# Cross attention with running softmax over 8192 keys, then token layers

A Trainium2 kernel in raw Bass, and a series of changes to it. Each change is traced through the code, then its result is given.

The printed part runs cross attention in 32 steps, eight key chunks by four head groups, each step covering eight key blocks. The tensor engine makes scores into two PSUM buffers, the scalar engine writes their exponentials into a four-slot ring `probs`, and the tensor engine weighs them with `V` into `numer`. Row maxima for the following step come from `MX` products in two ring banks, which the vector engine reduces and turns into a shift row and a difference `drop`, whose exponential the scalar engine takes as the rescale factor `alpha`. Pool rescales `acc` and `den` and sums most blocks into `psum`; the PSUM tile `side` is shared by the denominator sums and the key and value projections. Counting semaphores order the engines, several of them with an initial increment that stands for a step before the first.

## The inputs

The reference program's inputs, by name, type and shape:

~~~text
x: float32 [1, 512, 512]
ctx_1024: float32 [1, 8192, 512]
L0_xattn_Wq: float32 [512, 512]
L0_xattn_bq: float32 [512]
L0_xattn_Wk: float32 [512, 512]
L0_xattn_bk: float32 [512]
L0_xattn_Wv: float32 [512, 512]
L0_xattn_bv: float32 [512]
L0_xattn_Wo: float32 [512, 512]
L0_xattn_bo: float32 [512]
L0_attn_w_qkv: float32 [512, 1536]
L0_attn_proj_matrix: float32 [16, 32, 128]
L0_attn_w_out: float32 [512, 512]
L0_attn_b_out: float32 [512]
L0_ffn_W1: float32 [2048, 512]
L0_ffn_b1: float32 [2048]
L0_ffn_W2: float32 [512, 2048]
L0_ffn_b2: float32 [512]
~~~

## The kernel

This version passes the check below. Parts that the changes do not touch are left out, as marked.

~~~python
from contextlib import ExitStack
import concourse.bass as bass
from concourse import mybir
F32 = mybir.dt.float32
F16 = mybir.dt.float16
BF16 = mybir.dt.bfloat16
ALU = mybir.AluOpType
ACT = mybir.ActivationFunctionType
AXX = mybir.AxisListType.X
RMAX = bass.bass_isa.ReduceOp.max
P = 128
E = 512
S = 512
KEYS = 8192
H = 16
D = E // H
HG = P // D
G = H // HG
KC = E // P
QT = S // P
CH = 1024
NCH = KEYS // CH
KB = CH // P
HALF = CH // 512
STEPS = NCH * G
PAIR = 2 * G
ROWS = 3 * D
SHIFT_UNIT = 64.0
SCALE = float(D) ** -0.5
FEAT = 128
FF = 2048
FT = FF // P
MAGIC = 1.5 * 2.0 ** 23
EPS = 1e-5
MX = [("MX", j, qt, kk) for j in range(HG) for qt in range(QT) for kk in range(HALF)]
PLAN = [MX[0:5], MX[5:10], MX[10:15], MX[15:20], MX[20:24], MX[24:28], MX[28:32], [("MB",)]]
SIDE = [("DN", 0), ("KP", 0), ("KP", 1), ("VP", 0), ("VP", 1)]
MX_END = 6
POOL_BLOCKS = 6
RING_P = 4
PER_STEP = sum(len(x) for x in PLAN)
FIRST = ([("KP0", m, h) for m in range(2) for h in range(HALF)]
         + [("XT", kc) for kc in range(KC)]
         + [("QP", g) for g in range(G)]
         + [("VP0", b) for b in range(KB)]
         + MX + [("MB",)])
BASE = len(FIRST)
def step_items(n):
    return PLAN if n + 1 < STEPS else [[] for row in PLAN]
def side_items(n):
    keep = {"DN": True, "KP": n + 2 < STEPS, "VP": n // G + 1 < NCH}
    return [x for x in SIDE if keep[x[0]]]
def first_item(n):
    return BASE + sum(len(r) for m in range(n) for r in step_items(m))
def cross_attention(nc, sb, ps, sem, ctx, t):
    Wk = sb("Wk", [P, KC, E], F32)
    Wv = sb("Wv", [P, KC, E], F32)
    bq = sb("bq", [P, G], F32)
    bk = sb("bk", [P, G], F32)
    ctxT = [sb(f"ctxT{i}", [P, KC, CH], F32) for i in range(2)]
    V = [sb(f"V{i}", [P, KB, E], F32) for i in range(2)]
    Wq = V[1][:, 0:KC, :]
    x = V[1][:, KC:KC + QT, :]
    Kpack = [sb(f"Kpack{g}", [P, HG, CH], F16) for g in range(G)]
    Qpack = sb("Qpack", [P, H, S], F16)
    kf = sb("kf", [P, CH], F32)
    KH = sb("KH", [P, CH], F16)
    KL = sb("KL", [P, CH], F16)
    probs = sb("probs", [P, RING_P, HG, S], F32)
    psum = sb("probs_sum", [P, HG, S], F32)
    ones = sb("ones", [P, D], F32)
    maxp = sb("maxp", [P, HG * QT, HALF], F32)
    cmax = sb("cmax", [P, HG * QT], F32)
    rmax = sb("rmax", [P, G, HG * QT], F32)
    mrep = sb("mrep", [P, QT, HG, D], F32)
    mq = [sb(f"mq{i}", [P, G, S], F16) for i in range(2)]
    drop = [sb(f"drop{i}", [P, S], F32) for i in range(2)]
    alpha = drop
    stats = sb("stats", [P, QT, 6], F32)
    mv = sb("mv", [P, QT, 2], F32)
    std = sb("std", [P, QT], F32)
    rstd = sb("rstd", [P, QT], F32)
    eps = t["eps"]
    ident, acc, den = t["ident"], t["acc"], t["den"]
    xn = probs[:, 0, :, :]
    xnT = probs[:, 1, :, :]
    qf = drop[1][:, :]
    packing = mrep[:, :, :, :].rearrange("p q j r -> p (q j r)").bitcast(F16)
    QH, QL = packing[:, 0:S], packing[:, S:2 * S]
    scores = [ps(f"scores{i}", [P, 2, S], F32) for i in range(2)]
    numer = ps("numer", [P, S], F32)
    side = ps("side", [P, S], F32)
    ring = [ps(f"ring{i}", [P, 512], F32) for i in range(2)]
    loaded = {k: sem(f"loaded_{k}") for k in ("x", "wk", "wq", "wv", "b")}
    ctx_loaded = [sem(f"ctx_loaded{i}") for i in range(2)]
    pool_setup = sem("pool_setup")
    ring_full = [sem(f"ring_full{i}") for i in range(2)]
    ring_free = [sem(f"ring_free{i}") for i in range(2)]
    side_full = sem("side_full")
    side_free = sem("side_free")
    norm = sem("norm")
    std_ready = sem("std_ready")
    xn_ready = sem("xn_ready")
    q_split = sem("q_split")
    q_packed = sem("q_packed")
    k_split = sem("k_split")
    k_packed = [sem(f"k_packed{g}") for g in range(G)]
    scores_ready = [sem(f"scores_ready{i}") for i in range(2)]
    probs_ready = [sem(f"probs_ready{i}") for i in range(2)]
    probs_used = sem("probs_used")
    max_parts = sem("max_parts")
    max_chain = sem("max_chain")
    mrep_ready = sem("mrep_ready")
    drop_ready = sem("drop_ready")
    alpha_ready = sem("alpha_ready")
    row_loaded = [sem(f"row_loaded{i}") for i in range(2)]
    scaled = sem("scaled")
    merged = sem("merged")
    pool_added = sem("pool_added")
    def slot(k):
        return k % 2
    def use(k, i, more=0):
        return k // 2 + more + (PER_STEP * PAIR // 2) * i
    def side_use(s, item, i, more=0):
        return (sum(len(side_items(n)) for n in range(s)) + side_items(s).index(item) + more
                + len(SIDE) * PAIR * i)
    def item_index(s, *item):
        if s is None:
            return FIRST.index(item)
        return first_item(s) + [it for row in step_items(s) for it in row].index(item)
    last_side = sum(len(side_items(n)) for n in range(STEPS)) + 1
    def loop(eng, body):
        turns = (NCH - 2) // 2
        with eng.Fori(0, turns) as i:
            for s in range(PAIR):
                body(s, i)
        for s in range(PAIR * turns, STEPS):
            body(s, 0)
    block = ctx.enter_context(nc.Block())
    @block.sync
    def _(sp):
        ctx_view = t["ctxT"].rearrange("(k p) n -> p k n", p=P)
        def pack_k(g):
            for j in range(HG):
                rows = slice(D * j, D * (j + 1))
                sp.dma_start(Kpack[g][0:D, j, :], KH[rows, :]).then_inc(k_packed[g], 16)
                sp.dma_start(Kpack[g][D:2 * D, j, :], KL[rows, :]).then_inc(k_packed[g], 16)
                sp.dma_start(Kpack[g][2 * D:3 * D, j, :], KH[rows, :]).then_inc(k_packed[g], 16)
        def shift_row(m_g, m_p, m_par):
            sp.dma_start(Qpack[ROWS:ROWS + 1, m_g * HG:(m_g + 1) * HG, :],
                         mq[m_p][0:P:D, m_g, :]).then_inc(row_loaded[m_par], 16)
# ... lines 152 to 156 left out
        for g in range(G):
            sp.wait_ge(q_split, g + 1)
            for j in range(HG):
                h, rows = g * HG + j, slice(D * j, D * (j + 1))
                sp.dma_start(Qpack[0:D, h, :], QH[rows, :]).then_inc(q_packed, 16)
                sp.dma_start(Qpack[D:2 * D, h, :], QH[rows, :]).then_inc(q_packed, 16)
                sp.dma_start(Qpack[2 * D:3 * D, h, :], QL[rows, :]).then_inc(q_packed, 16)
        k = item_index(None, "MB")
        sp.wait_ge(ring_free[slot(k)], use(k, 0, 2))
        shift_row(0, 0, 0)
        def step(s, i):
            g, c = s % G, s // G
            if s + 2 < STEPS:
                sp.wait_ge(k_split, s + 3 + PAIR * i)
                pack_k((s + 2) % G)
            if g == 2 and c + 2 < NCH:
                dst = ctxT[c % 2]
                cols = bass.ds(CH * (c + 2) + 2 * CH * i, CH)
# ... lines 175 to 182 left out
    def _(pool):
# ... lines 184 to 189 left out
        def split_k():
            pool.tensor_tensor(KL[:, :], kf[:, :], KH[:, :], ALU.subtract).then_inc(k_split, 1)
        pool.sem_inc(pool_added, POOL_BLOCKS - 1)
        for half in range(HALF):
            k = item_index(None, "KP0", 0, half)
            pool.wait_ge(ring_free[slot(k)], use(k, 0, 2))
        split_k()
        for half in range(HALF):
            k = item_index(None, "KP0", 1, half)
            pool.wait_ge(ring_free[slot(k)], use(k, 0, 2))
        split_k()
        def step(s, i):
            g, c = s % G, s // G
            pool.wait_ge(alpha_ready, s + 1 + PAIR * i)
            pool.wait_ge(merged, s + 1 + PAIR * i)
            pool.tensor_tensor(acc[:, g, :], acc[:, g, :], alpha[s % 2][:, :], ALU.mult).then_inc(scaled, 1)
            pool.wait_ge(side_free, side_use(s, ("DN", 0), i, 2))
            pool.tensor_tensor(den[:, g, :], den[:, g, :], alpha[s % 2][:, :], ALU.mult).then_inc(scaled, 1)
            for b in range(1, POOL_BLOCKS):
                if b == 1:
                    pool.wait_ge(side_full, side_use(s, ("DN", 0), i, 1))
                for half in range(2):
                    pool.wait_ge(probs_ready[half], KB * s + b + 2 + KB * PAIR * i)
                first = probs[:, 0, :, :] if b == 1 else psum[:, :, :]
                if b > 1:
                    pool.wait_ge(pool_added, (POOL_BLOCKS - 1) * (s + 1) + b - 1 + (POOL_BLOCKS - 1) * PAIR * i)
                pool.tensor_tensor(psum[:, :, :], first, probs[:, b % RING_P, :, :], ALU.add).then_inc(pool_added, 1)
                if b == 3 and s + 2 < STEPS:
                    pool.wait_ge(side_free, side_use(s, ("KP", HALF - 1), i, 2))
                    split_k()
        loop(pool, step)
    @block.scalar
    def _(act):
        act.dma_start(x[:, :, :], t["x_in"].rearrange("(q p) n -> p q n", p=P)).then_inc(loaded["x"], 16)
        act.dma_start(bq[:, :], t["bq"]).then_inc(loaded["b"], 16)
        act.dma_start(bk[:, :], t["bk"]).then_inc(loaded["b"], 16)
        act.sem_inc(probs_ready[0], 1)
        act.sem_inc(probs_ready[1], 1)
        def free(instr, k):
            return instr.then_inc(ring_free[slot(k)], 1)
        def k_out(g, half, src):
            cols = slice(512 * half, 512 * (half + 1))
            act.activation(kf[:, cols], src[:, :], ACT.Identity, bias=bk[:, g:g + 1])
            return act.activation(KH[:, cols], src[:, :], ACT.Identity, bias=bk[:, g:g + 1])
        act.wait_ge(loaded["b"], 32)
        k = 0
        for it in FIRST:
            if it[0] == "KP0":
                _, m, half = it
                if m > 0:
                    act.wait_ge(k_packed[m - 1], 16 * 3 * HG)
                act.wait_ge(ring_full[slot(k)], use(k, 0, 1))
                free(k_out(m, half, ring[slot(k)]), k)
                if (m, half) == (1, HALF - 1):
                    act.wait_ge(norm, 2)
                    act.activation(std[:, :], mv[:, :, 1], ACT.Sqrt, bias=eps[:, 0:1]).then_inc(std_ready, 1)
            elif it[0] == "QP":
                g = it[1]
                if g > 0:
                    act.wait_ge(q_split, g)
                act.wait_ge(ring_full[slot(k)], use(k, 0, 1))
                free(act.activation(qf, ring[slot(k)][:, :], ACT.Identity, bias=bq[:, g:g + 1]), k)
            elif it[0] == "VP0":
                act.wait_ge(ring_full[slot(k)], use(k, 0, 1))
                free(act.activation(V[0][:, it[1], :], ring[slot(k)][:, :], ACT.Copy), k)
            k += 1
        act.wait_ge(drop_ready, 1)
        act.activation(alpha[0][:, :], drop[0][:, :], ACT.Exp, scale=SHIFT_UNIT * SCALE).then_inc(alpha_ready, 1)
        def step(s, i):
            g, c = s % G, s // G
            for b in range(KB):
                for half in range(2):
                    act.wait_ge(scores_ready[half], KB * s + b + 1 + KB * PAIR * i)
                    if half == 0:
                        act.wait_ge(probs_used, KB * s + b + 1 + KB * PAIR * i)
                        before = (b - RING_P) % KB
                        if before < POOL_BLOCKS:
                            of_this = max(before, 1) if b >= RING_P else 0
                            act.wait_ge(pool_added, (POOL_BLOCKS - 1) * (s + 1 + PAIR * i) + of_this)
                        else:
                            act.wait_ge(side_full, side_use(s, ("DN", 0), i, 1))
                    act.activation(probs[:, b % RING_P, 2 * half:2 * half + 2, :], scores[half][:, :, :], ACT.Exp,
                                   scale=SCALE).then_inc(probs_ready[half], 1)
                it = SIDE[(b + 1) // 2] if b % 2 else None
                if it in side_items(s):
                    act.wait_ge(side_full, side_use(s, it, i, 1))
                    if it[0] == "KP":
                        if it[1] == 0:
                            m = s + 1
                            act.wait_ge(k_packed[m % G], 16 * 3 * HG * (m // G + 1) + 2 * 16 * 3 * HG * i)
                        k_out((s + 2) % G, it[1], side).then_inc(side_free, 1)
                    else:
                        act.activation(V[(c + 1) % 2][:, 2 * g + it[1], :], side[:, :], ACT.Copy).then_inc(side_free, 1)
            if s + 1 < STEPS:
                act.wait_ge(drop_ready, s + 2 + PAIR * i)
                act.wait_ge(scaled, 2 * (s + 1) + 2 * PAIR * i)
                act.activation(alpha[(s + 1) % 2][:, :], drop[(s + 1) % 2][:, :], ACT.Exp,
                               scale=SHIFT_UNIT * SCALE).then_inc(alpha_ready, 1)
        loop(act, step)
    @block.vector
    def _(dve):
        dve.memset(ones[:, :], 1.0)
        for g in range(G):
            dve.memset(Kpack[g][ROWS:ROWS + 1, :, :], SHIFT_UNIT)
        dve.memset(eps[:, :], EPS).then_inc(norm, 1)
        dve.memset(acc[:, :, :], 0.0)
        dve.memset(den[:, :, :], 0.0)
        dve.memset(psum[:, :, :], 0.0)
        for b in range(POOL_BLOCKS, KB):
            dve.memset(probs[:, b % RING_P, :, :], 0.0)
        dve.memset(rmax[:, :, :], -3.0e38)
        dve.memset(mq[1][:, :, :], 60000.0).then_inc(merged, 1)
        dve.wait_ge(loaded["x"], 16)
        for q in range(QT):
            dve.bn_stats(stats[:, q, :], x[:, q, :]).then_inc(max_chain, 1)
        dve.wait_ge(max_chain, QT)
        for q in range(QT):
            ins = dve.bn_aggr(mv[:, q, :], stats[:, q, :])
        ins.then_inc(norm, 1)
        dve.wait_ge(std_ready, 1)
        dve.reciprocal(rstd[:, :], std[:, :]).then_inc(max_chain, 1)
        dve.wait_ge(max_chain, QT + 1)
        for q in range(QT):
            ins = dve.tensor_scalar(xn[:, q, :], x[:, q, :], mv[:, q, 0:1], rstd[:, q:q + 1],
                                    ALU.subtract, ALU.mult)
        ins.then_inc(xn_ready, 1)
        chain = [QT + 1]
        def free(instr, k):
            return instr.then_inc(ring_free[slot(k)], 1)
        def max_part(it, k, i):
            _, j, qt, kk = it
            dve.wait_ge(ring_full[slot(k)], use(k, i, 1))
            free(dve.reduce_max(maxp[:, j * QT + qt, kk:kk + 1], ring[slot(k)][:, :], axis=AXX), k)
        def running_max(g, k_last, i, turn):
            dve.wait_ge(ring_free[slot(k_last)], use(k_last, i, 2))
            dve.wait_ge(ring_free[slot(k_last - 1)], use(k_last - 1, i, 2))
            dve.reduce_max(cmax[:, :], maxp[:, :, :], axis=AXX).then_inc(max_parts, 1)
            dve.wait_ge(max_parts, 2 * turn + 1 + 2 * PAIR * i)
            dve.tensor_tensor(rmax[:, g, :], rmax[:, g, :], cmax[:, :], ALU.max).then_inc(max_parts, 1)
            dve.wait_ge(max_parts, 2 * turn + 2 + 2 * PAIR * i)
            spread = rmax[:, g, :].rearrange("p (j q) -> p q j", j=HG).unsqueeze(3).broadcast_to([P, QT, HG, D])
            dve.tensor_copy(mrep[:, :, :, :], spread).then_inc(mrep_ready, 1)
        def shift(m_g, m_p, m_par, k, i, turn):
            dve.wait_ge(ring_full[slot(k)], use(k, i, 1))
            free(dve.tensor_scalar(mq[m_p][:, m_g, :], ring[slot(k)][:, :], -1.0 / SHIFT_UNIT, None, ALU.mult), k)
            dve.wait_ge(ring_free[slot(k)], use(k, i, 2))
            if turn is not None:
                dve.wait_ge(alpha_ready, turn + PAIR * i)
            dve.tensor_tensor(drop[m_par][:, :], mq[m_p][:, m_g, :], mq[1 - m_p][:, m_g, :],
                              ALU.subtract).then_inc(drop_ready, 1)
        for k, it in enumerate(FIRST):
            if it[0] == "XT":
                dve.wait_ge(ring_full[slot(k)], use(k, 0, 1))
                free(dve.tensor_copy(xnT[:, it[1], :], ring[slot(k)][:, :]), k)
            elif it[0] == "QP":
                dve.wait_ge(ring_free[slot(k)], use(k, 0, 2))
                if it[1] > 0:
                    dve.wait_ge(q_packed, 16 * 3 * HG * it[1])
                dve.tensor_copy(QH, qf).then_inc(max_chain, 1)
                chain[0] += 1
                dve.wait_ge(max_chain, chain[0])
                dve.tensor_tensor(QL, qf, QH, ALU.subtract).then_inc(q_split, 1)
            elif it[0] == "MX":
                max_part(it, k, 0)
                k_last = k
            elif it[0] == "MB":
                dve.wait_ge(q_packed, 16 * 3 * H)
                running_max(0, k_last, 0, 0)
                shift(0, 0, 0, k, 0, None)
        def denominators(s, i):
            dve.wait_ge(side_full, side_use(s, ("DN", 0), i, 1) if s < STEPS else last_side)
            gb = (s - 1) % G
            dve.tensor_tensor(den[:, gb, :], den[:, gb, :], side[:, :], ALU.add).then_inc(side_free, 1)
        def step(s, i):
            g, c = s % G, s // G
            m = s + 1
            k = first_item(s)
            k_last = None
            for b, row in enumerate(step_items(s)):
                for n, it in enumerate(row):
                    if it[0] == "MX":
                        max_part(it, k, i)
                        k_last = k
                        if (b, n) == (0, 2):
                            denominators(s, i)
                    elif it[0] == "MB":
                        shift(m % G, (m // G) % 2, m % 2, k, i, s + 1)
                    k += 1
                if b == 0 and not row:
                    denominators(s, i)
                if b == MX_END and k_last is not None:
                    running_max(m % G, k_last, i, m)
            dve.wait_ge(probs_used, KB * (s + 1) + RING_P + KB * PAIR * i)
            dve.wait_ge(scaled, 2 * (s + 1) + 2 * PAIR * i)
            dve.tensor_tensor(acc[:, g, :], acc[:, g, :], numer[:, :], ALU.add).then_inc(merged, 1)
        loop(dve, step)
        denominators(STEPS, 0)
    @block.tensor
    def _(pe):
        pe.sem_inc(ring_free[0], 1)
        pe.sem_inc(ring_free[1], 1)
        pe.sem_inc(side_free, 1)
        pe.sem_inc(probs_used, RING_P)
        def claim(k, i):
            pe.wait_ge(ring_free[slot(k)], use(k, i, 1))
            return ring[slot(k)]
        def full(instr, k):
            instr.then_inc(ring_full[slot(k)], 1)
        def k_product(g, src, half, k, i):
            out = claim(k, i)
            for kc in range(KC):
                ins = pe.matmul(out[:, :], Wk[:, kc, g * P:(g + 1) * P], src[:, kc, 512 * half:512 * (half + 1)],
                                start=kc == 0, stop=kc == KC - 1)
            full(ins, k)
        def v_product(src, kb, k, i):
            out = claim(k, i)
            for kc in range(KC):
                ins = pe.matmul(out[:, :], src[:, kc, kb * P:(kb + 1) * P], Wv[:, kc, :],
                                start=kc == 0, stop=kc == KC - 1)
            full(ins, k)
        def max_product(g, it, k, i):
            _, j, qt, kk = it
            out = claim(k, i)
            full(pe.matmul(out[:, :], Qpack[0:ROWS, g * HG + j, qt * P:(qt + 1) * P],
                           Kpack[g][0:ROWS, j, 512 * kk:512 * (kk + 1)], start=True, stop=True), k)
        def max_rows(k, i, turn):
            pe.wait_ge(mrep_ready, turn + PAIR * i)
            out = claim(k, i)
            for qt in range(QT):
                ins = pe.matmul(out[:, qt * P:(qt + 1) * P], mrep[:, qt, :, :].rearrange("p j r -> p (j r)"),
                                ident[:, :], start=True, stop=True)
            full(ins, k)
        pe.wait_ge(loaded["wk"], 16)
        pe.wait_ge(ctx_loaded[0], 16)
        for k, it in enumerate(FIRST):
            if it[0] == "KP0":
                k_product(it[1], ctxT[0], it[2], k, 0)
            elif it[0] == "XT":
                if it[1] == 0:
                    pe.wait_ge(xn_ready, 1)
# ... lines 430 to 433 left out
                full(ins, k)
            elif it[0] == "QP":
                if it[1] == 0:
                    pe.wait_ge(loaded["wq"], 16)
                    pe.wait_ge(ring_free[slot(k - 1)], use(k - 1, 0, 2))
                    pe.wait_ge(ring_free[slot(k - 2)], use(k - 2, 0, 2))
                out = claim(k, 0)
                for kc in range(KC):
                    ins = pe.matmul(out[:, :], Wq[:, kc, it[1] * P:(it[1] + 1) * P], xnT[:, kc, :],
                                    start=kc == 0, stop=kc == KC - 1)
                full(ins, k)
            elif it[0] == "VP0":
                if it[1] == 0:
                    pe.wait_ge(loaded["wv"], 16)
                v_product(ctxT[0], it[1], k, 0)
            elif it[0] == "MX":
                if it[1:] == (0, 0, 0):
                    pe.wait_ge(q_packed, 16 * 3 * H)
                    pe.wait_ge(k_packed[0], 16 * 3 * HG)
                max_product(0, it, k, 0)
            else:
                max_rows(k, 0, 1)
        def denominators(s, i):
            pe.wait_ge(side_free, side_use(s, ("DN", 0), i, 1) if s < STEPS else last_side)
            for b in range(POOL_BLOCKS, KB + 1):
                if b == KB:
                    pe.wait_ge(pool_added, (POOL_BLOCKS - 1) * (s + 1 + PAIR * i))
                tile = psum if b == KB else probs[:, b % RING_P, :, :]
                for j in range(HG):
                    ins = pe.matmul(side[D * j:D * (j + 1), :], ones[:, :], tile[:, j, :],
                                    start=b == POOL_BLOCKS, stop=b == KB)
            ins.then_inc(side_full, 1)
        def weigh(s, b, i):
            c, g = s // G, s % G
            for half in range(2):
                pe.wait_ge(probs_ready[half], KB * s + b + 2 + KB * PAIR * i)
            if b == 0:
                pe.wait_ge(merged, s + 1 + PAIR * i)
            for j in range(HG):
                h = g * HG + j
                ins = pe.matmul(numer[D * j:D * (j + 1), :], V[c % 2][:, b, h * D:(h + 1) * D],
                                probs[:, b % RING_P, j, :], start=b == 0, stop=b == KB - 1)
            ins.then_inc(probs_used, 1)
        def step(s, i):
            c, g = s // G, s % G
            m, m2 = s + 1, s + 2
            pe.wait_ge(row_loaded[s % 2], 16 * (s // 2 + 1) + 16 * (PAIR // 2) * i)
            def item(it, k):
                if it[0] == "MX":
                    if it[1:] == (0, 0, 0):
                        pe.wait_ge(k_packed[m % G], 16 * 3 * HG * (m // G + 1) + 2 * 16 * 3 * HG * i)
                    max_product(m % G, it, k, i)
                else:
                    max_rows(k, i, s + 2)
            def side_product(it, kc):
                if kc == 0:
                    pe.wait_ge(side_free, side_use(s, it, i, 1))
                if it[0] == "KP":
                    cc, kg, half = m2 // G, m2 % G, it[1]
                    if kc == 0 and half == 0:
                        pe.wait_ge(ctx_loaded[cc % 2], 16 * (cc // 2 + 1) + 16 * i)
                    ins = pe.matmul(side[:, :], Wk[:, kc, kg * P:(kg + 1) * P],
                                    ctxT[cc % 2][:, kc, 512 * half:512 * (half + 1)], start=kc == 0, stop=kc == KC - 1)
                else:
                    cc, kb = c + 1, 2 * g + it[1]
                    if kc == 0 and it[1] == 0:
                        pe.wait_ge(ctx_loaded[cc % 2], 16 * (cc // 2 + 1) + 16 * i)
                    ins = pe.matmul(side[:, :], ctxT[cc % 2][:, kc, kb * P:(kb + 1) * P], Wv[:, kc, :],
                                    start=kc == 0, stop=kc == KC - 1)
                if kc == KC - 1:
                    ins.then_inc(side_full, 1)
            k = first_item(s)
            for b, row in enumerate(step_items(s)):
                todo = list(zip(row, range(k, k + len(row))))
                k += len(row)
                for half in range(2):
                    pe.wait_ge(probs_ready[half], KB * s + b + 1 + KB * PAIR * i)
                    for jj in range(2):
                        j = 2 * half + jj
                        ins = pe.matmul(scores[half][:, jj, :], Kpack[g][0:ROWS + 1, j, b * P:(b + 1) * P],
                                        Qpack[0:ROWS + 1, g * HG + j, :], start=True, stop=True)
                    ins.then_inc(scores_ready[half], 1)
                    if todo and todo[0][0][0] == "MX":
                        item(*todo.pop(0))
                if b == 0:
                    denominators(s, i)
                else:
                    weigh(s, b - 1, i)
                if todo:
                    item(*todo.pop(0))
                it = SIDE[b // 2 + 1]
                for kc in range(KC // 2):
                    if it in side_items(s):
                        side_product(it, KC // 2 * (b % 2) + kc)
                    if todo:
                        item(*todo.pop(0))
            weigh(s, KB - 1, i)
        loop(pe, step)
        denominators(STEPS, 0)
def tokens(nc, sb, ps, sem, ctx, t):
    x = sb("x", [P, QT, E], F32)
# ... lines 535 to 635 left out
    def _(pool):
        pool.wait_ge(w_loaded["x"], 16)
        pool.wait_ge(w_loaded["bo"], 16)
        for q in range(QT):
            ins = pool.tensor_tensor(x[:, q, :], x[:, q, :], bo[:, :], ALU.add)
        ins.then_inc(xb_ready, 1)
        pool.tensor_copy(identb[:, :], ident[:, :])
# ... lines 643 to 647 left out
        for w, wq, inv, rows in ((W1, W1q, small[:, 2:3], KC), (W2, W2q, small[:, 3:4], FT)):
            width = 8192 // rows
            for r in range(0, rows, rows // 4):
                v = w[:, r:r + rows // 4, :]
                pool.tensor_scalar(v, v, inv, MAGIC, ALU.mult, ALU.add).then_inc(w_step, 1)
                pool.wait_ge(w_step, n + 1)
                pool.tensor_scalar(v, v, MAGIC - 127.0, MAGIC + 127.0, ALU.max, ALU.min).then_inc(w_step, 1)
                pool.wait_ge(w_step, n + 2)
                n += 2
                pool.tensor_scalar(wq[:, r:r + rows // 4, :], v, -MAGIC, None, ALU.add).then_inc(w_quant, 1)
        pool.wait_ge(w_loaded["bout"], 16)
        pool.wait_ge(x_new, 1)
        for q in range(QT):
            ins = pool.tensor_tensor(x[:, q, :], x[:, q, :], bout[:, :], ALU.add)
        ins.then_inc(xb_ready, 1)
        pool.wait_ge(y_range, 1)
# ... lines 664 to 666 left out
        for q in range(QT):
            ins = pool.tensor_tensor(x[:, q, :], x[:, q, :], b2[:, :], ALU.add)
        ins.then_inc(xb_ready, 1)
        pool.wait_ge(h_range, 1)
        pool.partition_all_reduce(small[:, 16:18], small[:, 14:16], P, RMAX).then_inc(h_all, 1)
    @block.scalar
    def _(act):
        act.wait_ge(stat_ready, 1)
        act.activation(std[:, :], mv[:, :, 1], ACT.Sqrt, bias=eps[:, 0:1]).then_inc(std_ready, 1)
        for k in range(3 * G):
            act.wait_ge(qkv_full, k + 1)
            src = bank[k % 4]
            if k < G:
                dst = qT[:, k, :]
            elif k < 2 * G:
                dst = kT[:, k - G, :]
            else:
                dst = vones[:, k - 2 * G, :, 0:D]
                src = src[:, :].rearrange("p (h d) -> p h d", d=D)
            act.activation(dst, src if k >= 2 * G else src[:, :], ACT.Copy).then_inc(qkv_out, 1)
        for hd in range(H):
            act.wait_ge(q_scores, hd + 1)
# ... lines 689 to 706 left out
    def _(dve):
        chain = [0]
        def link(ins):
            chain[0] += 1
            ins.then_inc(own, 1)
            dve.wait_ge(own, chain[0])
# ... lines 713 to 725 left out
        def residual(turn):
            dve.wait_ge(xb_ready, turn)
            for q in range(QT):
                dve.wait_ge(proj_out, QT * (turn - 1) + q + 1)
                ins = dve.tensor_tensor(x[:, q, :], bank[4 + q][:, :], x[:, q, :], ALU.add)
            ins.then_inc(x_new, 1)
            dve.wait_ge(x_new, turn)
        def affine_scale(at, lohi, inv, scale, lo, hi):
            v = small
            link(dve.tensor_tensor(v[:, scale], v[:, at], v[:, lohi], ALU.add))
            link(dve.tensor_scalar(v[:, scale], v[:, scale], 1.0 / 255.0, 1e-8, ALU.mult, ALU.max))
            link(dve.reciprocal(v[:, inv], v[:, scale]))
            link(dve.tensor_tensor(v[:, lo], v[:, lohi], v[:, inv], ALU.mult))
            link(dve.tensor_scalar(v[:, lo], v[:, lo], MAGIC, MAGIC, ALU.add, ALU.subtract))
            link(dve.tensor_scalar(v[:, lo], v[:, lo], -128.0, None, ALU.add))
            link(dve.tensor_scalar(v[:, lo], v[:, lo], -128.0, 127.0, ALU.max, ALU.min))
            link(dve.tensor_scalar(v[:, hi], v[:, lo], -1.0, MAGIC + 127.0, ALU.mult, ALU.add))
            link(dve.tensor_scalar(v[:, lo], v[:, lo], -1.0, MAGIC - 128.0, ALU.mult, ALU.add))
# ... lines 744 to 751 left out
        for g in range(G):
            dve.tensor_scalar(zT[:, g, :], acc[:, g, :], bv[:, g:g + 1], None, ALU.add).then_inc(z_ready, 1)
        residual(1)
        norm(1, xn).then_inc(xn_ready, 1)
# ... lines 756 to 758 left out
        for n, (k, w) in enumerate((("w1", W1), ("w2", W2))):
            dve.wait_ge(w_loaded[k], 16)
            dve.tensor_reduce(wmax[:, n:n + 1], w[:, :, :].rearrange("p a b -> p (a b)"), axis=AXX, op=ALU.max,
                              apply_absolute_value=True).then_inc(w_abs, 1)
        dve.wait_ge(w_all, 1)
        link(dve.tensor_scalar(small[:, 0:2], wmax[:, 2:4], 1.0 / 127.0, 1e-8, ALU.mult, ALU.max))
        dve.reciprocal(small[:, 2:4], small[:, 0:2]).then_inc(w_scale, 1)
        def elu(hd, dst, a, acts, out_sem):
            dve.wait_ge(acts, 2 * hd + 2)
            dve.scalar_tensor_tensor(dst, feat[a], 1.0, feat[a + 1], ALU.min, ALU.add).then_inc(out_sem, 1)
        for g in range(G):
            for j in range(HG):
# ... lines 771 to 795 left out
        link(dve.tensor_scalar(y, y, small[:, 11:12], small[:, 12:13], ALU.max, ALU.min))
        dve.tensor_scalar(yq[:, :, :].rearrange("p a b -> p (a b)"), y, -MAGIC, None, ALU.add).then_inc(y_quant, 1)
        dve.wait_ge(w_quant, 8)
        for kc in range(KC):
# ... lines 800 to 813 left out
        for r in range(4):
# ... lines 815 to 817 left out
            dve.tensor_scalar(hq[:, 4 * r:4 * r + 4, :].rearrange("p a b -> p (a b)"), v, -MAGIC, None,
                              ALU.add).then_inc(h_quant, 1)
        dve.wait_ge(xb_ready, 3)
        for q in range(QT):
            dve.wait_ge(out_full, q + 1)
            dve.scalar_tensor_tensor(xn[:, q, :], bank[4 + q][:, :], small[:, 23:24], x[:, q, :],
                                     ALU.mult, ALU.add).then_inc(out_ready, 1)
    @block.tensor
    def _(pe):
        def project(lhs, w, ready, turn):
            for q in range(QT):
                for g in range(G):
                    if q == 0:
                        pe.wait_ge(ready, g + 1)
                    ins = pe.matmul(bank[4 + q][:, :], lhs[:, g, q * P:(q + 1) * P], w[:, g, :],
                                    start=g == 0, stop=g == G - 1)
                ins.then_inc(proj_out, 1)
# ... lines 835 to 856 left out
        def features(hd):
            g, rows = hd // HG, slice(D * (hd % HG), D * (hd % HG + 1))
            if hd > 0:
                pe.wait_ge(q_acts, 2 * hd)
            pe.matmul(bank[0][:, :], proj[rows, g, :], qT[rows, g, :], start=True, stop=True).then_inc(q_scores, 1)
            if hd > 0:
                pe.wait_ge(k_acts, 2 * hd)
            for q in range(QT):
                ins = pe.matmul(bank[1][:, q * P:(q + 1) * P], kT[rows, g, q * P:(q + 1) * P], proj[rows, g, :],
                                start=True, stop=True)
            ins.then_inc(k_scores, 1)
        def state(hd):
            pe.wait_ge(k_feats, hd + 1)
            if hd >= 2:
                pe.wait_ge(kv_out, hd - 1)
            for q in range(QT):
                ins = pe.matmul(bank[2 + hd % 2][:, 0:D + 1], kfeat[hd % 2][:, q, :], vones[:, q, hd, :],
                                start=q == 0, stop=q == QT - 1)
            ins.then_inc(kv_full, 1)
# ... lines 876 to 916 left out
def program(nc, t, stop_after=None):
    with ExitStack() as outer:
        def makers(ctx):
            def sb(name, shape, dt):
                return ctx.enter_context(nc.sbuf_tensor(name, shape, dt))
            def ps(name, shape):
                return ctx.enter_context(nc.psum_tensor(name, shape, F32))
            def sem(name):
                return ctx.enter_context(nc.semaphore(name))
            return sb, (lambda name, shape, dt=F32: ps(name, shape)), sem
# ... lines 927 to 937 left out
def kernel(**inputs):
# ... lines 939 to 942 left out
    def columns(v):
        return np.ascontiguousarray(v.reshape(-1, P).T)
# ... lines 945 to 956 left out
    for name, v in host.items():
        arrays[f"in_{name}"] = np.ascontiguousarray(v)
        t[name] = nc.dram_tensor(f"in_{name}", v.shape, mybir.dt.from_np(v.dtype), kind="ExternalInput").ap()
    t["out"] = nc.dram_tensor("out", (S, E), F32, kind="ExternalOutput").ap()
# ... lines 961 to 964 left out
~~~

## The check

Each version is built for the chip and then run in the instruction-level simulator with its race detector on. The run must end, and the outputs must be finite and agree with the reference within bounds. A version can fail by a data race (a PSUM bank conflict among them), a semaphore race, a deadlock, NaN or inf, wrong values, a read of memory that it has not written, or a refusal by the build. The simulator fills memory that was never written with NaN and refuses most reads of bytes that still belong to an earlier tile.

## Change 1, to the kernel above

~~~diff
--- before.py
+++ after.py
@@ -36,7 +36,8 @@
 PLAN = [MX[0:5], MX[5:10], MX[10:15], MX[15:20], MX[20:24], MX[24:28], MX[28:32], [("MB",)]]
 SIDE = [("DN", 0), ("KP", 0), ("KP", 1), ("VP", 0), ("VP", 1)]
 MX_END = 6
-POOL_BLOCKS = 6
+POOL_BLOCKS = 5
+DVE_BLOCKS = 2
 RING_P = 4
 PER_STEP = sum(len(x) for x in PLAN)
 FIRST = ([("KP0", m, h) for m in range(2) for h in range(HALF)]
@@ -84,9 +85,9 @@
     ident, acc, den = t["ident"], t["acc"], t["den"]
     xn = probs[:, 0, :, :]
     xnT = probs[:, 1, :, :]
-    qf = drop[1][:, :]
-    packing = mrep[:, :, :, :].rearrange("p q j r -> p (q j r)").bitcast(F16)
-    QH, QL = packing[:, 0:S], packing[:, S:2 * S]
+    qf = probs[:, 2, 0, :]
+    QH = probs[:, 2, 1, :].bitcast(F16)[:, 0:S]
+    QL = probs[:, 2, 1, :].bitcast(F16)[:, S:2 * S]
     scores = [ps(f"scores{i}", [P, 2, S], F32) for i in range(2)]
     numer = ps("numer", [P, S], F32)
     side = ps("side", [P, S], F32)
@@ -117,6 +118,7 @@
     scaled = sem("scaled")
     merged = sem("merged")
     pool_added = sem("pool_added")
+    dve_added = sem("dve_added")
     def slot(k):
         return k % 2
     def use(k, i, more=0):
@@ -266,8 +268,10 @@
                         if before < POOL_BLOCKS:
                             of_this = max(before, 1) if b >= RING_P else 0
                             act.wait_ge(pool_added, (POOL_BLOCKS - 1) * (s + 1 + PAIR * i) + of_this)
+                        elif before == KB - 1:
+                            act.wait_ge(side_full, side_use(s, ("DN", 0), i, 1))
                         else:
-                            act.wait_ge(side_full, side_use(s, ("DN", 0), i, 1))
+                            act.wait_ge(dve_added, DVE_BLOCKS * s + before - POOL_BLOCKS + 1 + DVE_BLOCKS * PAIR * i)
                     act.activation(probs[:, b % RING_P, 2 * half:2 * half + 2, :], scores[half][:, :, :], ACT.Exp,
                                    scale=SCALE).then_inc(probs_ready[half], 1)
                 it = SIDE[(b + 1) // 2] if b % 2 else None
@@ -295,10 +299,10 @@
         dve.memset(acc[:, :, :], 0.0)
         dve.memset(den[:, :, :], 0.0)
         dve.memset(psum[:, :, :], 0.0)
-        for b in range(POOL_BLOCKS, KB):
-            dve.memset(probs[:, b % RING_P, :, :], 0.0)
+        dve.memset(probs[:, RING_P - 1, :, :], 0.0)
         dve.memset(rmax[:, :, :], -3.0e38)
         dve.memset(mq[1][:, :, :], 60000.0).then_inc(merged, 1)
+        dve.sem_inc(dve_added, DVE_BLOCKS)
         dve.wait_ge(loaded["x"], 16)
         for q in range(QT):
             dve.bn_stats(stats[:, q, :], x[:, q, :]).then_inc(max_chain, 1)
@@ -353,8 +357,8 @@
                 max_part(it, k, 0)
                 k_last = k
             elif it[0] == "MB":
+                running_max(0, k_last, 0, 0)
                 dve.wait_ge(q_packed, 16 * 3 * H)
-                running_max(0, k_last, 0, 0)
                 shift(0, 0, 0, k, 0, None)
         def denominators(s, i):
             dve.wait_ge(side_full, side_use(s, ("DN", 0), i, 1) if s < STEPS else last_side)
@@ -379,6 +383,17 @@
                     denominators(s, i)
                 if b == MX_END and k_last is not None:
                     running_max(m % G, k_last, i, m)
+                if b == KB - 1:
+                    for d in range(DVE_BLOCKS):
+                        bb = POOL_BLOCKS + d
+                        if d == 0:
+                            dve.wait_ge(pool_added, (POOL_BLOCKS - 1) * (s + 2 + PAIR * i))
+                        else:
+                            dve.wait_ge(dve_added, DVE_BLOCKS * (s + 1 + PAIR * i) + d)
+                        for half in range(2):
+                            dve.wait_ge(probs_ready[half], KB * s + bb + 2 + KB * PAIR * i)
+                        dve.tensor_tensor(psum[:, :, :], psum[:, :, :], probs[:, bb % RING_P, :, :],
+                                          ALU.add).then_inc(dve_added, 1)
             dve.wait_ge(probs_used, KB * (s + 1) + RING_P + KB * PAIR * i)
             dve.wait_ge(scaled, 2 * (s + 1) + 2 * PAIR * i)
             dve.tensor_tensor(acc[:, g, :], acc[:, g, :], numer[:, :], ALU.add).then_inc(merged, 1)
@@ -455,13 +470,10 @@
                 max_rows(k, 0, 1)
         def denominators(s, i):
             pe.wait_ge(side_free, side_use(s, ("DN", 0), i, 1) if s < STEPS else last_side)
-            for b in range(POOL_BLOCKS, KB + 1):
-                if b == KB:
-                    pe.wait_ge(pool_added, (POOL_BLOCKS - 1) * (s + 1 + PAIR * i))
-                tile = psum if b == KB else probs[:, b % RING_P, :, :]
+            pe.wait_ge(dve_added, DVE_BLOCKS * (s + 1 + PAIR * i))
+            for tile, start in ((probs[:, (KB - 1) % RING_P, :, :], True), (psum, False)):
                 for j in range(HG):
-                    ins = pe.matmul(side[D * j:D * (j + 1), :], ones[:, :], tile[:, j, :],
-                                    start=b == POOL_BLOCKS, stop=b == KB)
+                    ins = pe.matmul(side[D * j:D * (j + 1), :], ones[:, :], tile[:, j, :], start=start, stop=not start)
             ins.then_inc(side_full, 1)
         def weigh(s, b, i):
             c, g = s // G, s % G
~~~

The change makes the vector engine sum blocks 5 and 6 into `psum`, counted by `dve_added`, and places `qf`, `QH` and `QL` in `probs` slot 2. Two things are to be checked: whether every reader of a `probs` slot finishes before the scalar engine rewrites it, and whether the waits on `dve_added`, `pool_added` and `side_full` form no cycle across steps.

Block `b` uses slot `b % 4`. Before writing it, the scalar engine waits for `probs_used` of 8s+b+1; with the initial 4, that is the weighing of the slot's previous block. The summing readers follow. Block 0 waits for `pool_added` of 4(s+1), all of step s-1. Blocks 1 and 2 wait for `dve_added` of 2s+1 and 2s+2, the two adds of step s-1. Block 3 waits for the `("DN", 0)` `side_full`, whose matmuls read slot 3. Blocks 4 to 7 wait for this step's Pool adds 1, 1, 2 and 3. Reads of `qf`, `QH` and `QL` end before `q_packed` is 768, which the tensor engine awaits before any scores.

The vector adds of step s need Pool's four adds and the exponentials of blocks 5 and 6. Pool needs blocks up to 4, and of Pool's adds in this step the scalar engine's blocks 5 and 6 need only 1 and 2. None needs the tensor engine's step s+1, whose `denominators` awaits 2(s+2) and then releases Pool's next overwrite of `psum`. Every edge points forward.

Verdict: it passes the check.

Result: the version passed the check.

## Change 2, on top of change 1

~~~diff
--- before.py
+++ after.py
@@ -268,10 +268,8 @@
                         if before < POOL_BLOCKS:
                             of_this = max(before, 1) if b >= RING_P else 0
                             act.wait_ge(pool_added, (POOL_BLOCKS - 1) * (s + 1 + PAIR * i) + of_this)
-                        elif before == KB - 1:
+                        else:
                             act.wait_ge(side_full, side_use(s, ("DN", 0), i, 1))
-                        else:
-                            act.wait_ge(dve_added, DVE_BLOCKS * s + before - POOL_BLOCKS + 1 + DVE_BLOCKS * PAIR * i)
                     act.activation(probs[:, b % RING_P, 2 * half:2 * half + 2, :], scores[half][:, :, :], ACT.Exp,
                                    scale=SCALE).then_inc(probs_ready[half], 1)
                 it = SIDE[(b + 1) // 2] if b % 2 else None
~~~

The change makes the scalar engine wait on `side_full` for `("DN", 0)` before reusing the slots of blocks 5 and 6, in place of `dve_added`. Two things are to be checked: whether that `side_full` count implies that the vector engine's reads of those `probs` slots have finished, and whether the tensor engine can complete `denominators` without the exponentials held by this wait.

At blocks 1, 2 and 3 of step s, `before` is 5, 6 and 7, and all three now wait for `side_full` at `side_use(s, ("DN", 0), i, 1)`. That increment sits on the final matmul of `denominators(s, i)`, behind `pe.wait_ge(dve_added, DVE_BLOCKS * (s + 1 + PAIR * i))`. With the initial 2 and two adds per step, a count of 2(s+1) means both adds of step s-1 have completed. Those adds are the vector engine's reads of slots 1 and 2, so the new wait implies the old ones.

In row 0 the tensor engine reaches `denominators` after the block 0 scores and, except at step 31, two `MX` items. The scores need `probs_ready` of 8s+1, block 7 of step s-1. The two banks are freed by the final `max_part` and the `shift` of step s-1. `side_free` needs the evacuation of step s-1's last side product, and `dve_added` needs exponentials of step s-1. Nothing on this path uses blocks 1 to 3 of step s, so the held exponentials hold back nothing that frees them.

Verdict: it passes the check.

Result: the version passed the check.

## Change 3, on top of change 1

~~~diff
--- before.py
+++ after.py
@@ -268,9 +268,7 @@
                         if before < POOL_BLOCKS:
                             of_this = max(before, 1) if b >= RING_P else 0
                             act.wait_ge(pool_added, (POOL_BLOCKS - 1) * (s + 1 + PAIR * i) + of_this)
-                        elif before == KB - 1:
-                            act.wait_ge(side_full, side_use(s, ("DN", 0), i, 1))
-                        else:
+                        elif before < POOL_BLOCKS + DVE_BLOCKS:
                             act.wait_ge(dve_added, DVE_BLOCKS * s + before - POOL_BLOCKS + 1 + DVE_BLOCKS * PAIR * i)
                     act.activation(probs[:, b % RING_P, 2 * half:2 * half + 2, :], scores[half][:, :, :], ACT.Exp,
                                    scale=SCALE).then_inc(probs_ready[half], 1)
~~~

The change drops the scalar engine's `side_full` wait before it overwrites the `probs` slot of block `KB - 1`, keeping the `dve_added` waits for blocks 5 and 6. Two things are to be checked: whether the remaining `dve_added` waits cover the slots the vector engine reads, and whether the remaining waits order the `denominators` matmuls' reads of slot 3 before that overwrite.

`POOL_BLOCKS + DVE_BLOCKS` is 7, so the new branch takes `before` equal to 5 and 6, at blocks 1 and 2. The awaited counts are 2s+1 and 2s+2. `dve_added` starts at 2 and gains two per step, so these are the first and second add of step s-1, which read slots 1 and 2. The vector engine reads no other slot in those adds, and this cover is complete.

`before` is 7 only at block 3, which rewrites slot 3. Its readers are `weigh` of block 7 of step s-1, counted by `probs_used` of 8s+4, and the `denominators` matmuls of step s. The scalar engine still executes `act.wait_ge(scores_ready[half], KB * s + b + 1 + KB * PAIR * i)` first, here 8s+4 on `scores_ready[0]`. The tensor engine issues those scores in row 3, and `denominators` in row 0 of the same step. The Trainium skill, in "TensorE: Matmul & The Clock Gate", states that matmuls start and complete in program order. The row 3 scores therefore complete after the slot 3 reads, at every step, including the last.

Verdict: it passes the check.

Result: the version passed the check.

## Change 4, on top of change 1

~~~diff
--- before.py
+++ after.py
@@ -374,12 +374,10 @@
                     if it[0] == "MX":
                         max_part(it, k, i)
                         k_last = k
-                        if (b, n) == (0, 2):
-                            denominators(s, i)
                     elif it[0] == "MB":
                         shift(m % G, (m // G) % 2, m % 2, k, i, s + 1)
                     k += 1
-                if b == 0 and not row:
+                if b == 0:
                     denominators(s, i)
                 if b == MX_END and k_last is not None:
                     running_max(m % G, k_last, i, m)
~~~

The change moves the vector engine's `denominators` call from after the third `MX` item of row 0 to the end of that row in every step. Two things are to be checked: whether the tensor engine can issue all five `MX` items of row 0 before it needs the `side_free` from that call, and whether `side` is added to `den` exactly once per step.

In row 0 the tensor engine pops one `MX` item after each half of the scores, calls `denominators`, pops a third item, and enters the `kc` loop. There `side_product` for `("KP", 0)` comes before the fourth item, and at `kc == 0` it waits for `side_free`. At step 0 that count is `side_use` 1 plus 1, which is 2. Only `pe.sem_inc(side_free, 1)` has run, so the count is 1, and three of the five items are out.

The vector engine now makes its call after all five `max_part` turns. The call itself stands once per row 0, so `den` would get each sum exactly once, but it is never reached. The fourth item has index 56, slot 0, and needs `ring_full[0]` of 29, while the tensor engine has given 28.

The tensor engine waits for the vector engine's `side_free`, and the vector engine waits for item 56, which stands behind that wait. The scalar engine's own `side_free` increment follows scores of row 1, also behind it. Pool and the `k_split` readers stall in turn.

Verdict: it deadlocks.

Result: the version deadlocked.

~~~text
DeadlockException: Deadlock detected!
simulate(): machine quiescent with 8 timeline(s) still parked — deadlock:
  Core 0: ACT waits for PE, PE waits for ACT.
  The program has branches, so an instruction said to be still to come may never run.
  Core 0: ACT is stuck at I-1050 (EventSemaphore, just before kernel.py:275): scores_ready0 (Sem124) is 1 and must be >= 2. PE I-4464 (Matmult, kernel.py:523) adds 1 on each pass of its loop, and PE is stuck in that loop at I-9342; 127 more instructions would add to it.
  Core 0: PE is stuck at I-9342 (FusedRegOps, just before kernel.py:505): side_free (Sem113) is 1 and must be >= 2. ACT I-1070 (Activation, kernel.py:235) would add 1, but comes 7 instructions after I-1050, where ACT is stuck; 68 more instructions would add to it.
[cut]
~~~

## Change 5, on top of change 1

~~~diff
--- before.py
+++ after.py
@@ -299,10 +299,10 @@
         dve.memset(acc[:, :, :], 0.0)
         dve.memset(den[:, :, :], 0.0)
         dve.memset(psum[:, :, :], 0.0)
-        dve.memset(probs[:, RING_P - 1, :, :], 0.0)
+        for b in range(POOL_BLOCKS, KB):
+            dve.memset(probs[:, b % RING_P, :, :], 0.0)
         dve.memset(rmax[:, :, :], -3.0e38)
         dve.memset(mq[1][:, :, :], 60000.0).then_inc(merged, 1)
-        dve.sem_inc(dve_added, DVE_BLOCKS)
         dve.wait_ge(loaded["x"], 16)
         for q in range(QT):
             dve.bn_stats(stats[:, q, :], x[:, q, :]).then_inc(max_chain, 1)
~~~

The change zeroes the `probs` slots of blocks 5 to 7 instead of slot 3 alone, and removes the initial `dve.sem_inc(dve_added, DVE_BLOCKS)`. Two things are to be checked: whether the memsets of slots 1 and 2 precede the writes of `xnT`, `qf`, `QH` and `QL`, and whether `dve_added` can reach the counts awaited in step 0 by `denominators` and the scalar engine.

With `POOL_BLOCKS` 5 the loop zeroes slots 1, 2 and 3. These memsets stand on the vector queue ahead of `bn_stats` and of the `xn` writes that raise `xn_ready`. The tensor engine awaits `xn_ready` before the `XT` items, and the copies into `xnT`, the scalar write of `qf` and the writes of `QH` and `QL` all use products made after that. The first place holds.

`dve_added` now starts at 0. The only lines that raise it are the vector engine's two adds under `if b == KB - 1:`, in row 7 of a step. In row 0 of step 0 the tensor engine issues items 53 and 54, then `denominators` waits for `dve_added` of 2.

The vector engine reduces those two items and then waits for item 55, `ring_full[1]` of 28. The tensor engine issues item 55 after `denominators`, so the vector engine never reaches row 7 and the tensor engine never leaves row 0. The scalar engine waits for `scores_ready[0]` of 2 from row 1, and would next need `dve_added` of 1. The circle is closed.

Verdict: it deadlocks.

Result: the version deadlocked.

~~~text
DeadlockException: Deadlock detected!
simulate(): machine quiescent with 41 timeline(s) still parked — deadlock:
  core 0 I-1050: parked on SemWait { wait: SyncWait { sync_type: semaphore, id: 124, ant_name: Some("scores_ready0"), wait_mode: sem_ge_reg, wait_value: None, wait_reg: Some("Activation_tmp_1047") }, receive_overhead_ns: 4 }
  core 0 I-144: parked on SemWait { wait: SyncWait { sync_type: semaphore, id: 119, ant_name: Some("k_split"), wait_mode: sem_ge_reg, wait_value: None, wait_reg: Some("SP_tmp_141") }, receive_overhead_ns: 0 }
  core 0 I-2482: parked on SemWait { wait: SyncWait { sync_type: semaphore, id: 109, ant_name: Some("ring_full1"), wait_mode: sem_ge_reg, wait_value: None, wait_reg: Some("DVE_tmp_2477") }, receive_overhead_ns: 7 }
[cut]
~~~

## Change 6, on top of change 1

~~~diff
--- before.py
+++ after.py
@@ -85,9 +85,9 @@
     ident, acc, den = t["ident"], t["acc"], t["den"]
     xn = probs[:, 0, :, :]
     xnT = probs[:, 1, :, :]
-    qf = probs[:, 2, 0, :]
-    QH = probs[:, 2, 1, :].bitcast(F16)[:, 0:S]
-    QL = probs[:, 2, 1, :].bitcast(F16)[:, S:2 * S]
+    qf = drop[1][:, :]
+    packing = mrep[:, :, :, :].rearrange("p q j r -> p (q j r)").bitcast(F16)
+    QH, QL = packing[:, 0:S], packing[:, S:2 * S]
     scores = [ps(f"scores{i}", [P, 2, S], F32) for i in range(2)]
     numer = ps("numer", [P, S], F32)
     side = ps("side", [P, S], F32)
~~~

The change returns `qf` to `drop[1]` and `QH` and `QL` to the bytes of `mrep`, leaving the first `running_max` ahead of the vector engine's final `q_packed` wait. Two things are to be checked: whether all DMA reads of `QH` and `QL` finish before `running_max` writes `mrep`, and whether all reads of `qf` finish before `drop[1]` is next written.

Each group sends 12 DMAs out of `QH` and `QL`, so four groups bring `q_packed` to 16 * 3 * 16, which is 768. The tensor engine executes `pe.wait_ge(q_packed, 16 * 3 * H)` before the first `MX` product. On the vector engine 32 `max_part` turns each wait for the `ring_full` of one such product. `running_max` then waits for `ring_free` of the final two, and only afterwards copies into `mrep`. Every DMA read of those bytes has therefore landed before the copy, although the vector engine's own `q_packed` wait stands behind it.

`qf` in `drop[1]` is written by the scalar engine, which for later groups waits `act.wait_ge(q_split, g)`. Its readers are `dve.tensor_copy(QH, qf)` and the subtraction that raises `q_split`. The sync engine issues a group's DMAs after that increment, so 768 also means all four subtractions are complete. The first `shift` writes `drop[0]`; `drop[1]` is next written by the `shift` of step 0, where `m % 2` is 1. That follows `dve.wait_ge(q_packed, 16 * 3 * H)`, so no read of `qf` is outstanding.

Verdict: it passes the check.

Result: the version passed the check.
